# Low-rank embedding, per-token head attention and expert-choice mixture of experts

A Trainium2 kernel in raw Bass, and a series of changes to it. Each change is traced through the code, then its result is given.

With `E` 256, `T` 4096 and `NX` 48, the kernel runs eight chunks of 512 tokens (`NC` 8) through `embed_chunks`, which every engine but gpsimd walks as a software pipeline: step c embeds and normalises chunk c, projects and stores Q, K and V of chunk c − 1, and attends over chunk c − 2. The sync engine bounces Q, K and V through `qkv_dram` and reloads them, Q and V block-diagonally, into two slots of `q_bd`, `k_op` and `v_bd`, which `scores` and `value_product` read. A second phase takes 32 tiles through the output projection, a second norm and the router, and `max`, `max_index` and `match_replace` then pick 128 candidates for each expert in each half of the tokens, which a merge cuts to 128 tokens per expert. A third phase gathers those tokens, applies two weight layers per expert from a ring of twelve slots laid over `big`, and adds the result into `out`. Counting semaphores order the engines, and later phases reuse `work`, `big` and `y_t` through carved views.

## The inputs

The reference program's inputs, by name, type and shape:

~~~text
x: int32 [2, 2048]
L0_tok_A: float32 [50257, 64]
L0_tok_B: float32 [64, 256]
L0_attn_Wq: float32 [256, 256]
L0_attn_bq: float32 [256]
L0_attn_Wk: float32 [256, 256]
L0_attn_bk: float32 [256]
L0_attn_Wv: float32 [256, 256]
L0_attn_bv: float32 [256]
L0_attn_Wo: float32 [256, 256]
L0_attn_bo: float32 [256]
L0_ffn_Wr: float32 [48, 256]
L0_ffn_W1: float32 [48, 4, 256, 256]
L0_ffn_b1: float32 [48, 4, 256]
L0_ffn_W2: float32 [48, 4, 256, 64]
L0_ffn_b2: float32 [48, 4, 64]
~~~

## The kernel

This version passes the check below.

~~~python
from contextlib import ExitStack
import concourse.bass as bass
from concourse import mybir
P = 128
F32 = mybir.dt.float32
BF16 = mybir.dt.bfloat16
I32 = mybir.dt.int32
U32 = mybir.dt.uint32
ALU = mybir.AluOpType
ACT = mybir.ActivationFunctionType
AX = mybir.AxisListType
LN_EPS = 1e-5
LOWEST = -3.0e38
def wait_from_first(eng, sem, count):
    if isinstance(count, int) and count <= 0:
        return
    eng.wait_ge(sem, count)
def tower_kernel(nc, ids, A, B, WqT, WkT, WvT, WoT, bqkv, bo, WrT, W1, b1T, W2, b2, out):
    RANK, E = B.shape
    NX, _, EW = W1.shape
    T = ids.shape[0] * ids.shape[1]
    NB, S = 2, T // 2
    NT = T // P
    H, D = 16, E // 16
    NH2 = E // P
    CH = 512
    TC = CH // P
    NC = T // CH
    QT = S // P
    SUB = 4
    MID = EW // (NH2 * SUB)
    MH = MID // P
    KO = E // SUB
    CAP = int(1.5 * T / NX)
    SCALE = 1.0 / float(D) ** 0.5
    G = CH // 8
    assert CAP == P and NB * NX <= P and NC % 2 == 0 and G == 64 and 8 * D == P and H == D
    h_dram = nc.dram_tensor("h_dram", [T, E], F32).ap()
    qkv_dram = nc.dram_tensor("qkv_dram", [NC, 3, E, CH], F32).ap()
    xn_dram = nc.dram_tensor("xn_dram", [T, E], F32).ap()
    ctx = ExitStack()
    with ctx:
        def sb(name, shape, dt=F32):
            return ctx.enter_context(nc.sbuf_tensor(name, shape, dt))
        def sem(name):
            return ctx.enter_context(nc.semaphore(name))
        big = sb("big", [P, 4 * P * G])
        q_bd = [big[:, n * P * G:(n + 1) * P * G].rearrange("p (m g) -> p m g", g=G) for n in (0, 1)]
        v_bd = [big[:, n * P * G:(n + 1) * P * G].rearrange("p (m g) -> p m g", g=G) for n in (2, 3)]
        WN = EW + SUB * MH * KO
        WB = 4
        WS = 12
        w_slot = [big[:, s * WN:(s + 1) * WN] for s in range(WS)]
        k_op = sb("k_op", [P, 2, H, G])
        y_t = sb("y_t", [P, NH2, NB, H, P])
        work = sb("work", [P, 5760])
        ident = sb("ident", [P, P])
        eps = sb("eps", [P, 1])
        pad = sb("pad", [P, 2])
        ids_sb = sb("ids_sb", [P, NT], I32)
        b_sb = sb("b_sb", [2 * RANK, E])
        bqkv_sb = sb("bqkv_sb", [P, 3 * NH2])
        bo_sb = sb("bo_sb", [P, E])
        wo_sb = sb("wo_sb", [P, NH2, E])
        wr_sb = sb("wr_sb", [P, NH2, NX])
        b1_sb = sb("b1_sb", [P, NX * SUB * MH])
        bn6 = sb("bn6", [P, 2, 6])
        mean_var = sb("mean_var", [P, 2, 2])
        std = sb("std", [P, 2])
        rstd = sb("rstd", [P, 2])
        rows_sb = sb("rows_sb", [P, 2 * TC, RANK])
        def carve(base, at, n):
            return base[:, at:at + n], at + n
        at = 0
        wqkv_sb, at = carve(work, at, 3 * NH2 * E)
        wqkv_sb = wqkv_sb.rearrange("p (w h e) -> p w h e", w=3, h=NH2)
        xnT, at = carve(work, at, 2 * NH2 * CH)
        xnT = xnT.rearrange("p (k h t) -> p k h t", k=2, h=NH2)
        rowsT, at = carve(work, at, P)
        h_sb, at = carve(work, at, 2 * E)
        h_sb = h_sb.rearrange("p (k e) -> p k e", k=2)
        xn, at = carve(work, at, 2 * E)
        xn = xn.rearrange("p (k e) -> p k e", k=2)
        prob = sb("prob", [P, G, H])
        prob_t = sb("prob_t", [P, G * H])
        row_max = sb("row_max", [P, G])
        row_sum = sb("row_sum", [P, G])
        qkv_sb, at = carve(work, at, 2 * CH)
        qkv_sb = qkv_sb.rearrange("p (k t) -> p k t", k=2)
        assert at <= 5760
        at = 0
        res_sb, at = carve(work, at, 2 * E)
        res_sb = res_sb.rearrange("p (k e) -> p k e", k=2)
        h2_sb, at = carve(work, at, 2 * E)
        h2_sb = h2_sb.rearrange("p (k e) -> p k e", k=2)
        xn2, at = carve(work, at, 2 * E)
        xn2 = xn2.rearrange("p (k e) -> p k e", k=2)
        att_sb, at = carve(work, at, 2 * E)
        att_sb = att_sb.rearrange("p (k h r) -> p k h r", k=2, h=NH2)
        xn2T, at = carve(work, at, 2 * E)
        xn2T = xn2T.rearrange("p (k e) -> p k e", k=2)
        logits, at = carve(work, at, S)
        LP = 64 + NX
        assert at <= 5760
        y_flat = y_t[:, :, :, :, :].rearrange("p w b h r -> p (w b h r)")
        at = 0
        top, at = carve(y_flat, at, CAP)
        top_at, at = carve(y_flat, at, CAP)
        top_atf, at = carve(y_flat, at, CAP)
        topT, at = carve(y_flat, at, P)
        topiT, at = carve(y_flat, at, P)
        b2_sb, at = carve(y_flat, at, WB * E)
        b2_sb = b2_sb.rearrange("p (k e) -> p k e", k=WB)
        flip, at = carve(y_flat, at, P)
        first_row, at = carve(y_flat, at, P)
        ones, at = carve(y_flat, at, P)
        sel_mask, at = carve(y_flat, at, NX)
        sel_v, at = carve(y_flat, at, NX)
        sel_max, at = carve(y_flat, at, NX)
        sel_w, at = carve(y_flat, at, NX)
        sel_if, at = carve(y_flat, at, NX)
        sel_rden, at = carve(y_flat, at, NX)
        rev_if, at = carve(y_flat, at, NX)
        tok_idx, at = carve(y_flat, at, NX)
        tok_idx = tok_idx.bitcast(I32)
        at = 0
        xg, at = carve(work, at, 4 * E)
        xg = xg.rearrange("p (k e) -> p k e", k=4)
        xgT, at = carve(work, at, 2 * E)
        xgT = xgT.rearrange("p (k e) -> p k e", k=2)
        act, at = carve(work, at, 2 * SUB * MH * P)
        act = act.rearrange("p (k s t) -> p k s t", k=2, t=P)
        y_sb, at = carve(work, at, 4 * E)
        y_sb = y_sb.rearrange("p (k e) -> p k e", k=4)
        assert at <= 5760
        bank = [ctx.enter_context(nc.psum_tensor(f"bank{i}", [P, CH], F32)) for i in range(4)]
        sc_ps = ctx.enter_context(nc.psum_tensor("sc_ps", [P, 2, CH], F32))
        pt_ps = ctx.enter_context(nc.psum_tensor("pt_ps", [P, 2, CH], F32))
        s_const = sem("s_const")
        s_id = sem("s_id")
        s_zero = sem("s_zero")
        s_ids = sem("s_ids")
        s_w = sem("s_w")
        s_rows = [sem(f"s_rows{k}") for k in range(8)]
        s_rowsT = sem("s_rowsT")
        s_rowsT_sb = sem("s_rowsT_sb")
        s_h = sem("s_h")
        s_h_sb = sem("s_h_sb")
        s_h_st = [sem(f"s_h_st{k}") for k in range(2)]
        s_bn = sem("s_bn")
        s_mv = sem("s_mv")
        s_std = sem("s_std")
        s_rstd = sem("s_rstd")
        s_xn = sem("s_xn")
        s_xT = sem("s_xT")
        s_xT_sb = sem("s_xT_sb")
        s_qkv = sem("s_qkv")
        s_qkv_sb = sem("s_qkv_sb")
        s_qkv_st = [sem(f"s_qkv_st{k}") for k in range(2)]
        s_ops = [sem(f"s_ops{k}") for k in range(2)]
        s_sc = sem("s_sc")
        s_max = sem("s_max")
        s_sub = sem("s_sub")
        s_exp = sem("s_exp")
        s_sum = sem("s_sum")
        s_rsum = sem("s_rsum")
        s_prob = sem("s_prob")
        s_pt = sem("s_pt")
        s_pt_sb = sem("s_pt_sb")
        s_pv = sem("s_pv")
        s_y = sem("s_y")
        t_att = sem("t_att")
        t_res = [sem(f"t_res{k}") for k in range(2)]
        t_o = sem("t_o")
        t_add = sem("t_add")
        t_h2 = sem("t_h2")
        t_h2_st = [sem(f"t_h2_st{k}") for k in range(2)]
        t_bn = sem("t_bn")
        t_mv = sem("t_mv")
        t_std = sem("t_std")
        t_rstd = sem("t_rstd")
        t_xn = sem("t_xn")
        t_xn_st = [sem(f"t_xn_st{k}") for k in range(2)]
        t_xT = sem("t_xT")
        t_xT_sb = sem("t_xT_sb")
        t_lg = sem("t_lg")
        t_lg_sb = sem("t_lg_sb")
        c_fill = sem("c_fill")
        c_top = sem("c_top")
        c_T = sem("c_T")
        c_T_sb = sem("c_T_sb")
        c_rev = sem("c_rev")
        c_dve = sem("c_dve")
        c_exp = sem("c_exp")
        c_sum = sem("c_sum")
        c_done = sem("c_done")
        e_w = [sem(f"e_w{k}") for k in range(WS)]
        e_b2 = [sem(f"e_b2{k}") for k in range(WB)]
        e_xg = [sem(f"e_xg{k}") for k in range(4)]
        e_xgT = sem("e_xgT")
        e_xgT_sb = sem("e_xgT_sb")
        e_h = sem("e_h")
        e_act = sem("e_act")
        e_y = sem("e_y")
        e_yb = sem("e_yb")
        e_y_sb = sem("e_y_sb")
        e_out = sem("e_out")
        block = ctx.enter_context(nc.Block())
        PROJ = ((0,), (1, 2), (3, 4), (5,))
        OPS = 16 * 24
        prob_f = prob[:, :, :].rearrange("p g h -> p (g h)")
        def load_weights(eng, e, s):
            eng.dma_start(w_slot[s][:, 0:EW], W1[bass.ds(e, 1), :, :].rearrange("a p n -> (a p) n")).then_inc(e_w[s], 16)
            eng.dma_start(w_slot[s][:, EW:WN], W2[bass.ds(e, 1), :, :].rearrange("a p n -> (a p) n")).then_inc(e_w[s], 16)
        def embed_chunks(eng, step):
            for c in range(4):
                step(c, c % 2, True, c >= 1, c >= 2)
            with eng.Fori(2, NC // 2) as i:
                for u in range(2):
                    step(2 * i + u, u, True, True, True)
            step(NC, 0, False, True, True)
            step(NC + 1, 1, False, False, True)
        @block.sync
        def _(sp):
            sp.dma_start(ids_sb[:, :], ids).then_inc(s_ids, 16)
            for k in range(2):
                sp.dma_start(b_sb[k * RANK:(k + 1) * RANK, :], B).then_inc(s_w, 16)
            for n, w in enumerate((WqT, WkT, WvT)):
                sp.dma_start(wqkv_sb[:, n, :, :], w.rearrange("(h p) e -> p h e", p=P)).then_inc(s_w, 16)
            sp.dma_start(bqkv_sb[:, :], bqkv).then_inc(s_w, 16)
            sp.dma_start(wo_sb[:, :, :], WoT.rearrange("(h p) e -> p h e", p=P)).then_inc(s_w, 16)
            sp.dma_start(wr_sb[:, :, :], WrT.rearrange("(h p) e -> p h e", p=P)).then_inc(s_w, 16)
            sp.dma_start(bo_sb[:, :], bo.to_broadcast([P, E])).then_inc(s_w, 16)
            sp.dma_start(b1_sb[:, :], b1T).then_inc(s_w, 16)
            h_rows = h_dram.rearrange("(c b t u) e -> c t b u e", b=8, t=8, u=8)
            def store_h(c, j):
                k = j % 2
                sp.wait_ge(s_h_sb, c * TC + j + 1)
                for tt in range(2):
                    if j == TC - 1 and tt == 1:
                        wait_from_first(sp, s_pv, c - 2)
                    sp.dma_start(h_rows[bass.ds(c, 1), 2 * j + tt, :, :, :].rearrange("c b u e -> (c b) u e"),
                                 h_sb[G * tt:G * tt + G, k, :]).then_inc(s_h_st[k], 16)
            def store_qkv(c, n):
                sp.wait_ge(s_qkv_sb, 6 * c + n + 1)
                sp.dma_start(qkv_dram[bass.ds(c, 1), n // 2, (n % 2) * P:(n % 2) * P + P, :]
                             .rearrange("c f t -> (c f) t"), qkv_sb[:, n % 2, :]).then_inc(s_qkv_st[n % 2], 16)
            def load_operands(c, cp):
                sp.wait_ge(s_qkv_st[0], 48 * (c + 1))
                sp.wait_ge(s_qkv_st[1], 48 * (c + 1))
                for t in range(8):
                    r = slice(D * t, D * t + D)
                    src = [qkv_dram[bass.ds(c, 1), w, :, G * t:G * t + G] for w in range(3)]
                    sp.dma_start(q_bd[cp][r, H * t:H * t + H, :], src[0].rearrange("c (h d) g -> (c d) h g", d=D)
                                 ).then_inc(s_ops[cp], 16)
                    sp.dma_start(k_op[r, cp, :, :], src[1].rearrange("c (h d) g -> (c d) h g", d=D)
                                 ).then_inc(s_ops[cp], 16)
                    sp.dma_start(v_bd[cp][r, D * t:D * t + D, :], src[2].rearrange("c (h d) g -> (c h) d g", d=D)
                                 ).then_inc(s_ops[cp], 16)
            def sp_step(c, cp, front, project, attend):
                for j in range(TC):
                    if front:
                        store_h(c, j)
                    if project:
                        for n in PROJ[j]:
                            store_qkv(c - 1, n)
                if project:
                    if isinstance(c, int) and c == 1:
                        sp.wait_ge(s_zero, 4)
                    if not front:
                        sp.wait_ge(s_pv, c - 2)
                    load_operands(c - 1, 1 - cp)
            embed_chunks(sp, sp_step)
            sp.wait_ge(s_pv, NC)
            for s in range(WS):
                sp.dma_start(w_slot[s][:, 0:EW], W1[s, :, :]).then_inc(e_w[s], 16)
                sp.dma_start(w_slot[s][:, EW:WN], W2[s, :, :]).then_inc(e_w[s], 16)
            for k in range(2):
                sp.wait_ge(s_h_st[k], 2 * 16 * NT // 2)
            def load_res(t, k):
                wait_from_first(sp, t_add, t - 1)
                sp.dma_start(res_sb[:, k, :], h_dram[bass.ds(t * P, P), :]).then_inc(t_res[k], 16)
            def store_tile(t, k):
                sp.wait_ge(t_h2, t + 1)
                sp.dma_start(out[bass.ds(t * P, P), :], h2_sb[:, k, :]).then_inc(t_h2_st[k], 16)
                sp.wait_ge(t_xn, t + 1)
                sp.dma_start(xn_dram[bass.ds(t * P, P), :], xn2[:, k, :]).then_inc(t_xn_st[k], 16)
            load_res(0, 0)
            load_res(1, 1)
            with sp.Fori(0, NT // 2 - 1) as i:
                for k in range(2):
                    store_tile(2 * i + k, k)
                    load_res(2 * i + k + 2, k)
            for k in range(2):
                store_tile(NT - 2 + k, k)
            sp.wait_ge(t_att, NT)
            for e in range(WB):
                sp.dma_start(b2_sb[:, e, :], b2[e:e + 1, :].to_broadcast([P, E])).then_inc(e_b2[e], 16)
            def refill(e, s):
                new = sp.snap(e + WS)
                sp.wait_ge(e_y, e + 1)
                load_weights(sp, new, s)
                refill_bias(e, s)
            def refill_bias(e, s):
                sp.wait_ge(e_yb, e + 1)
                sp.dma_start(b2_sb[:, s % WB, :], b2[bass.ds(e + WB, 1), :].to_broadcast([P, E])
                             ).then_inc(e_b2[s % WB], 16)
            with sp.Fori(0, NX // WS - 1) as i:
                for s in range(WS):
                    refill(i * WS + s, s)
            for s in range(WS - WB):
                refill_bias(NX - WS + s, s)
            sp.wait_ge(e_out, 16 * NX)
        @block.gpsimd
        def _(pool):
            pool.memset(ident[:, :], 0.0).then_inc(s_id, 1)
            pool.memset(eps[:, :], LN_EPS).then_inc(s_const, 1)
            pool.wait_ge(s_id, 1)
            pool.affine_select(out=ident[:, :], in_=ident[:, :], compare_op=ALU.not_equal, fill=1.0,
                               base=0, pattern=[[-1, P]], channel_multiplier=1).then_inc(s_const, 1)
            for n in range(2):
                pool.memset(v_bd[n][:, :, :], 0.0).then_inc(s_zero, 1)
            pool.wait_ge(s_ids, 16)
            for t in range(NT):
                k = t % (2 * TC)
                if t >= 2 * TC:
                    pool.wait_ge(s_rowsT, (t - 2 * TC) // 2 + 1)
                pool.indirect_dma_start(out=rows_sb[:, k, :], out_offset=None, in_=A,
                                        in_offset=bass.IndirectOffsetOnAxis(ap=ids_sb[:, t:t + 1], axis=0)
                                        ).then_inc(s_rows[k], 16)
            pool.wait_ge(s_y, 2 * NC)
            def lay_tile(t, b, tt, k):
                wait_from_first(pool, t_o, t - 1)
                pool.tensor_copy(att_sb[:, k, :, :],
                                 y_t[:, :, bass.ds(b, 1), bass.ds(tt, 1), :].rearrange("p h b t r -> p h (b t r)")
                                 ).then_inc(t_att, 1)
            lay_tile(0, 0, 0, 0)
            lay_tile(1, 0, 1, 1)
            with pool.Fori(1, NT // 2) as i:
                for k in range(2):
                    t = 2 * i + k
                    lay_tile(t, t // QT, t % QT, k)
            pool.wait_ge(t_att, NT)
            pool.memset(flip[:, :], 0.0).then_inc(s_id, 1)
            pool.memset(first_row[:, :], 0.0).then_inc(s_id, 1)
            pool.memset(ones[:, :], 1.0).then_inc(s_const, 1)
            pool.wait_ge(s_id, 3)
            pool.affine_select(out=flip[:, :], in_=flip[:, :], compare_op=ALU.not_equal, fill=1.0,
                               base=1 - P, pattern=[[1, P]], channel_multiplier=1).then_inc(s_const, 1)
            pool.affine_select(out=first_row[:, :], in_=first_row[:, :], compare_op=ALU.not_equal, fill=1.0,
                               base=0, pattern=[[0, P]], channel_multiplier=1).then_inc(s_const, 1)
            pool.wait_ge(c_done, 2)
            for k in range(2):
                pool.wait_ge(t_xn_st[k], 16 * NT // 2)
                pool.wait_ge(t_h2_st[k], 16 * NT // 2)
            def fetch(e):
                if e >= 4:
                    pool.wait_ge(e_xgT, e - 3)
                pool.indirect_dma_start(out=xg[:, e % 4, :], out_offset=None, in_=xn_dram,
                                        in_offset=bass.IndirectOffsetOnAxis(ap=tok_idx[:, e:e + 1], axis=0)
                                        ).then_inc(e_xg[e % 4], 16)
            def add_out(e):
                pool.wait_ge(e_y_sb, e + 1)
                if e > 0:
                    pool.wait_ge(e_out, 16 * e)
                pool.indirect_dma_start(out=out, out_offset=bass.IndirectOffsetOnAxis(ap=tok_idx[:, e:e + 1], axis=0),
                                        in_=y_sb[:, e % 4, :], in_offset=None, compute_op=ALU.add).then_inc(e_out, 16)
            for e in range(NX + 2):
                if e < NX:
                    fetch(e)
                if e >= 2:
                    add_out(e - 2)
        @block.tensor
        def _(pe):
            pe.wait_ge(s_const, 2)
            pe.wait_ge(s_w, 16 * 10)
            def embed(t, j, slot, use):
                k = j % 2
                if k == 0:
                    pe.wait_ge(s_rows[slot], 16 * use)
                    pe.wait_ge(s_rows[slot + 1], 16 * use)
                    wait_from_first(pe, s_xT_sb, t - 1)
                    pe.transpose(bank[0][:, 0:P], rows_sb[:, slot:slot + 2, :].rearrange("p k r -> p (k r)"),
                                 ident[:, :]).then_inc(s_rowsT, 1)
                    pe.wait_ge(s_rowsT_sb, t // 2 + 1)
                else:
                    wait_from_first(pe, s_xT_sb, t - 1)
                r = slice(RANK * k, RANK * k + RANK)
                pe.matmul(bank[k][:, 0:E], rowsT[r, :], b_sb[r, :], start=True, stop=True).then_inc(s_h, 1)
            def xn_transpose(t, k):
                pe.wait_ge(s_xn, t + 1)
                for h in range(NH2):
                    last = pe.transpose(bank[k][:, h * P:(h + 1) * P], xn[:, k, h * P:(h + 1) * P], ident[:, :])
                last.then_inc(s_xT, 1)
            def project(c, cp, n):
                if n == 0:
                    pe.wait_ge(s_xT_sb, (c + 1) * TC)
                wait_from_first(pe, s_qkv_sb, 6 * c + n - 1)
                f = (n % 2) * P
                for h in range(NH2):
                    last = pe.matmul(bank[2 + n % 2][:, :], wqkv_sb[:, n // 2, h, f:f + P], xnT[:, cp, h, :],
                                     start=(h == 0), stop=(h == NH2 - 1))
                last.then_inc(s_qkv, 1)
            def scores(c, cp):
                pe.wait_ge(s_ops[cp], OPS * ((c - cp) // 2 + 1))
                wait_from_first(pe, s_y, 2 * c)
                for g in range(G):
                    last = pe.matmul(sc_ps[:, g // 32, (g % 32) * H:(g % 32 + 1) * H], q_bd[cp][:, :, g],
                                     k_op[:, cp, :, g], start=True, stop=True)
                last.then_inc(s_sc, 1)
            def prob_transpose(c):
                pe.wait_ge(s_prob, c + 1)
                wait_from_first(pe, s_pt_sb, c)
                for b in range(8):
                    last = pe.transpose(pt_ps[:, b // 4, (b % 4) * P:(b % 4 + 1) * P], prob_f[:, b * P:(b + 1) * P],
                                        ident[:, :])
                last.then_inc(s_pt, 1)
            def value_product(c, cp):
                pe.wait_ge(s_pt_sb, c + 1)
                for t in range(8):
                    for b in range(8):
                        g = 8 * t + b
                        last = pe.matmul(sc_ps[:, g // 32, (g % 32) * H:(g % 32 + 1) * H], v_bd[cp][:, :, g],
                                         prob_t[:, b * P + t * H:b * P + (t + 1) * H], start=True, stop=True)
                last.then_inc(s_pv, 1)
            def pe_step(c, cp, front, proj, attend):
                if attend:
                    scores(c - 2, cp)
                for j in range(TC):
                    t = c * TC + j
                    if front:
                        embed(t, j, cp * TC + j, (c - cp) // 2 + 1)
                    if j > 0 and front:
                        xn_transpose(t - 1, (j - 1) % 2)
                    if j == 0 and proj:
                        xn_transpose(t - 1, 1)
                    if proj:
                        for n in PROJ[j]:
                            project(c - 1, 1 - cp, n)
                if attend:
                    prob_transpose(c - 2)
                    value_product(c - 2, cp)
            embed_chunks(pe, pe_step)
            pe.wait_ge(s_y, 2 * NC)
            pe.wait_ge(s_qkv_sb, 6 * NC)
            def wo_product(t, k):
                pe.wait_ge(t_att, t + 1)
                wait_from_first(pe, t_add, t - 1)
                for h in range(NH2):
                    last = pe.matmul(bank[2 + k][:, 0:E], att_sb[:, k, h, :], wo_sb[:, h, :],
                                     start=(h == 0), stop=(h == NH2 - 1))
                last.then_inc(t_o, 1)
            def xn2_transpose(t, k):
                pe.wait_ge(t_xn, t + 1)
                wait_from_first(pe, t_xT_sb, t - 1)
                for h in range(NH2):
                    last = pe.transpose(bank[k][:, h * P:(h + 1) * P], xn2[:, k, h * P:(h + 1) * P], ident[:, :])
                last.then_inc(t_xT, 1)
            def router(t, k, b):
                pe.wait_ge(t_xT_sb, t + 1)
                wait_from_first(pe, t_lg_sb, t - 1)
                ps = sc_ps[64 * b:64 * b + NX, k, 0:P]
                for h in range(NH2):
                    last = pe.matmul(ps, wr_sb[:, h, :], xn2T[:, k, h * P:(h + 1) * P],
                                     start=(h == 0), stop=(h == NH2 - 1))
                last.then_inc(t_lg, 1)
            wo_product(0, 0)
            for b in range(NB):
                for t, k in ((b * QT + 1, 1),):
                    wo_product(t, k)
                    xn2_transpose(t - 1, 1 - k)
                    router(t - 1, 1 - k, b)
                with pe.Fori(1, QT // 2) as i:
                    for k in range(2):
                        t = b * QT + 2 * i + k
                        wo_product(t, k)
                        xn2_transpose(t - 1, 1 - k)
                        router(t - 1, 1 - k, b)
                if b == 0:
                    wo_product(QT, 0)
                xn2_transpose((b + 1) * QT - 1, 1)
                router((b + 1) * QT - 1, 1, b)
            pe.wait_ge(t_lg_sb, NT)
            pe.wait_ge(c_top, 2)
            pe.transpose(bank[0][:, 0:LP], top[0:LP, :], ident[0:LP, 0:LP]).then_inc(c_T, 1)
            pe.transpose(bank[1][:, 0:LP], top_atf[0:LP, :], ident[0:LP, 0:LP]).then_inc(c_T, 1)
            pe.wait_ge(s_const, 5)
            pe.wait_ge(c_T_sb, 2)
            pe.matmul(bank[2][:, 0:NX], flip[:, :], topT[:, 64:64 + NX], start=True, stop=True)
            pe.matmul(bank[2][:, 64:64 + NX], flip[:, :], topiT[:, 64:64 + NX], start=True, stop=True)
            pe.matmul(bank[2][:, 128:128 + NX], first_row[:, :], topT[:, 0:NX], start=True, stop=True)
            pe.matmul(bank[2][:, 192:192 + NX], first_row[:, :], topT[:, 64:64 + NX], start=True,
                      stop=True).then_inc(c_rev, 1)
            pe.wait_ge(c_exp, 1)
            pe.matmul(bank[3][:, 0:NX], ones[:, :], sel_w[:, :], start=True, stop=True).then_inc(c_sum, 1)
            pe.wait_ge(c_done, 2)
            h_bank = [sc_ps[:, 0, :], sc_ps[:, 1, :], pt_ps[:, 0, :], pt_ps[:, 1, :]]
            def tokens_transpose(e, k, s):
                pe.wait_ge(e_xg[s], 16 * ((e - s) // 4 + 1))
                wait_from_first(pe, e_xgT_sb, e - 1)
                for h in range(NH2):
                    last = pe.transpose(bank[k][:, h * P:(h + 1) * P], xg[:, s, h * P:(h + 1) * P], ident[:, :])
                last.then_inc(e_xgT, 1)
            def up(e, k, s, w_use):
                pe.wait_ge(e_xgT_sb, e + 1)
                pe.wait_ge(e_w[s], 32 * w_use)
                w1 = w_slot[s][:, 0:EW].rearrange("p (h s m) -> p h s m", h=NH2, s=SUB)
                for half in range(2):
                    wait_from_first(pe, e_act, 2 * e + half - 3)
                    for q in range(4):
                        ss, mh = (4 * half + q) // MH, (4 * half + q) % MH
                        for h in range(NH2):
                            last = pe.matmul(h_bank[2 * k + half][:, q * P:(q + 1) * P], w1[:, h, ss, mh * P:(mh + 1) * P],
                                             xgT[:, k, h * P:(h + 1) * P], start=(h == 0), stop=(h == NH2 - 1))
                    last.then_inc(e_h, 1)
            def down(e, k, s):
                w2 = w_slot[s][:, EW:EW + SUB * MH * KO].rearrange("p (s m k) -> p s m k", s=SUB, m=MH)
                pe.wait_ge(e_act, 2 * e + 2)
                wait_from_first(pe, e_yb, e - 1)
                for ss in range(SUB):
                    for mh in range(MH):
                        last = pe.matmul(bank[2 + k][:, ss * KO:(ss + 1) * KO], act[:, k, MH * ss + mh, :], w2[:, ss, mh, :],
                                         start=(mh == 0), stop=(mh == MH - 1))
                last.then_inc(e_y, 1)
            def expert(e, s, w_use):
                tokens_transpose(e, s % 2, s % 4)
                up(e, s % 2, s, w_use)
                if not (isinstance(e, int) and e == 0):
                    down(e - 1, (s + 1) % 2, (s - 1) % WS)
            for e in range(WS):
                expert(e, e, 1)
            with pe.Fori(1, NX // WS) as i:
                for s in range(WS):
                    expert(WS * i + s, s, i + 1)
            down(NX - 1, 1, WS - 1)
        @block.scalar
        def _(sc):
            def h_copy(c, j):
                t, k = c * TC + j, j % 2
                sc.wait_ge(s_h, t + 1)
                wait_from_first(sc, s_xn, t - 1)
                if not (isinstance(c, int) and c == 0 and j < 2):
                    sc.wait_ge(s_h_st[k], 32 * (c * (TC // 2) + j // 2))
                sc.activation(h_sb[:, k, :], bank[k][:, 0:E], ACT.Identity).then_inc(s_h_sb, 1)
            def root(t, k):
                sc.wait_ge(s_mv, t + 1)
                sc.activation(std[:, k:k + 1], mean_var[:, k, 1:2], ACT.Sqrt, bias=eps[:, :]).then_inc(s_std, 1)
            def xT_copy(c, cp, j):
                sc.wait_ge(s_xT, c * TC + j + 1)
                wait_from_first(sc, s_qkv, 6 * (c - 1))
                sc.activation(xnT[:, cp, :, j * P:(j + 1) * P], bank[j % 2][:, 0:E].rearrange("p (h t) -> p h t", h=NH2),
                              ACT.Identity).then_inc(s_xT_sb, 1)
            def bias_add(c, n):
                k = n % 2
                sc.wait_ge(s_qkv, 6 * c + n + 1)
                if not (isinstance(c, int) and c == 0 and n < 2):
                    sc.wait_ge(s_qkv_st[k], 16 * (3 * c + n // 2))
                src, dst = bank[2 + k][:, :], qkv_sb[:, k, :]
                if n // 2 == 2:
                    src = src.rearrange("p (g u) -> p g u", u=8)
                    dst = dst.rearrange("p (u g) -> p g u", u=8)
                sc.activation(dst, src, ACT.Identity, bias=bqkv_sb[:, n:n + 1]).then_inc(s_qkv_sb, 1)
            def exponentials(c):
                sc.wait_ge(s_sub, c + 1)
                sc.activation(prob[:, :, :], prob[:, :, :], ACT.Exp, scale=SCALE).then_inc(s_exp, 1)
            def prob_t_copy(c):
                sc.wait_ge(s_pt, c + 1)
                wait_from_first(sc, s_pv, c)
                sc.activation(prob_t[:, :], pt_ps[:, :, :].rearrange("p a x -> p (a x)"), ACT.Identity).then_inc(s_pt_sb, 1)
            def y_out(c, batch, part):
                sc.wait_ge(s_pv, c + 1)
                pv = sc_ps[:, :, :].rearrange("p a x -> p (a x)").rearrange("p (t w b h) -> p w b t h", w=2, b=8, h=H)
                yv = y_t[:, :, :, :, :].rearrange("p w b h (c q r) -> p w b c q r h", q=8, r=4)
                for w in range(2):
                    dst = yv[:, w, bass.ds(batch, 1), bass.ds(part, 1), :, :, :].rearrange("p b c q r h -> p (b c q) r h")
                    sc.activation(dst, pv[:, w, :, :, :], ACT.Identity).then_inc(s_y, 1)
            def act_step(c, cp, front, proj, attend):
                for j in range(TC):
                    if front:
                        h_copy(c, j)
                        root(c * TC + j, j % 2)
                    if j > 0 and front:
                        xT_copy(c, cp, j - 1)
                    if j == 0 and proj:
                        xT_copy(c - 1, 1 - cp, TC - 1)
                    if proj:
                        for n in PROJ[j]:
                            bias_add(c - 1, n)
                    if attend and j == 1:
                        exponentials(c - 2)
                if attend:
                    prob_t_copy(c - 2)
                    y_out(c - 2, (c - 2) // (NC // NB), (c - 2) % (NC // NB))
            embed_chunks(sc, act_step)
            def root2(t, k):
                sc.wait_ge(t_mv, t + 1)
                sc.activation(std[:, k:k + 1], mean_var[:, k, 1:2], ACT.Sqrt, bias=eps[:, :]).then_inc(t_std, 1)
            def xn2T_copy(t, k):
                sc.wait_ge(t_xT, t + 1)
                wait_from_first(sc, t_lg, t - 1)
                sc.activation(xn2T[:, k, :], bank[k][:, 0:E], ACT.Identity).then_inc(t_xT_sb, 1)
            def logits_out(t, k, b, tt):
                sc.wait_ge(t_lg, t + 1)
                sc.activation(logits[64 * b:64 * b + NX, bass.ds(tt * P, P)], sc_ps[64 * b:64 * b + NX, k, 0:P],
                              ACT.Identity).then_inc(t_lg_sb, 1)
            sc.wait_ge(c_fill, 1)
            root2(0, 0)
            for b in range(NB):
                root2(b * QT + 1, 1)
                xn2T_copy(b * QT, 0)
                logits_out(b * QT, 0, b, 0)
                with sc.Fori(1, QT // 2) as i:
                    for k in range(2):
                        t = b * QT + 2 * i + k
                        root2(t, k)
                        xn2T_copy(t - 1, 1 - k)
                        logits_out(t - 1, 1 - k, b, 2 * i + k - 1)
                if b == 0:
                    root2(QT, 0)
                xn2T_copy((b + 1) * QT - 1, 1)
                logits_out((b + 1) * QT - 1, 1, b, QT - 1)
            sc.wait_ge(c_dve, 8)
            sc.activation(sel_w[:, :], sel_v[:, :], ACT.Exp).then_inc(c_exp, 1)
            sc.wait_ge(c_done, 2)
            h_bank = [sc_ps[:, 0, :], sc_ps[:, 1, :], pt_ps[:, 0, :], pt_ps[:, 1, :]]
            def gelus(e, k):
                for half in range(2):
                    sc.wait_ge(e_h, 2 * e + half + 1)
                    if half == 0:
                        wait_from_first(sc, e_y, e - 1)
                    for q in range(4):
                        n = 4 * half + q
                        last = sc.activation(act[:, k, n, :], h_bank[2 * k + half][:, q * P:(q + 1) * P], ACT.Gelu,
                                             bias=b1_sb[:, bass.ds(e * SUB * MH + n, 1)])
                    last.then_inc(e_act, 1)
            for e in range(2):
                gelus(e, e)
            with sc.Fori(1, NX // 2) as i:
                for k in range(2):
                    gelus(2 * i + k, k)
        @block.vector
        def _(dve):
            for n in range(2):
                dve.memset(q_bd[n][:, :, :], 0.0).then_inc(s_zero, 1)
            def rowsT_copy(t):
                dve.wait_ge(s_rowsT, t // 2 + 1)
                wait_from_first(dve, s_h, t)
                dve.tensor_copy(rowsT[:, :], bank[0][:, 0:P]).then_inc(s_rowsT_sb, 1)
            def norm(src, dst, k, t, m_bn, m_mv, m_std, m_rstd, m_out):
                dve.bn_stats(bn6[:, k, :], src).then_inc(m_bn, 1)
                dve.wait_ge(m_bn, t + 1)
                dve.memset(pad[:, 0:1], 0.0)
                dve.bn_aggr(mean_var[:, k, :], bn6[:, k, :]).then_inc(m_mv, 1)
                dve.wait_ge(m_std, t + 1)
                dve.reciprocal(rstd[:, k:k + 1], std[:, k:k + 1]).then_inc(m_rstd, 1)
                dve.wait_ge(m_rstd, t + 1)
                dve.tensor_scalar(dst, src, mean_var[:, k, 0:1], rstd[:, k:k + 1], ALU.subtract,
                                  ALU.mult).then_inc(m_out, 1)
            def tile_norm(t, k):
                if k == 0:
                    rowsT_copy(t)
                dve.wait_ge(s_h_sb, t + 1)
                wait_from_first(dve, s_xT, t - 1)
                norm(h_sb[:, k, :], xn[:, k, :], k, t, s_bn, s_mv, s_std, s_rstd, s_xn)
            scores_v = sc_ps[:, :, :].rearrange("p a (g h) -> p (a g) h", h=H)
            def less_max(c):
                dve.wait_ge(s_sc, c + 1)
                dve.tensor_reduce(row_max[:, :], scores_v, axis=AX.X, op=ALU.max).then_inc(s_max, 1)
                dve.wait_ge(s_max, c + 1)
                wait_from_first(dve, s_pt, c)
                dve.tensor_tensor(prob[:, :, :], scores_v, row_max[:, :].unsqueeze(2).to_broadcast([P, G, H]),
                                  ALU.subtract).then_inc(s_sub, 1)
            def probabilities(c):
                dve.wait_ge(s_exp, c + 1)
                dve.tensor_reduce(row_sum[:, :], prob[:, :, :], axis=AX.X, op=ALU.add).then_inc(s_sum, 1)
                dve.wait_ge(s_sum, c + 1)
                dve.reciprocal(row_sum[:, :], row_sum[:, :]).then_inc(s_rsum, 1)
                dve.wait_ge(s_rsum, c + 1)
                dve.tensor_tensor(prob[:, :, :], prob[:, :, :], row_sum[:, :].unsqueeze(2).to_broadcast([P, G, H]),
                                  ALU.mult).then_inc(s_prob, 1)
            def dve_step(c, cp, front, proj, attend):
                for j in range(TC):
                    if front:
                        tile_norm(c * TC + j, j % 2)
                    if attend and j == 0:
                        less_max(c - 2)
                    if attend and j == 2:
                        probabilities(c - 2)
            embed_chunks(dve, dve_step)
            dve.wait_ge(s_pv, NC)
            for k in range(2):
                dve.wait_ge(s_h_st[k], 32 * NT // 2)
            dve.memset(logits[0:64, :], LOWEST).then_inc(c_fill, 1)
            def out_tile(t, k):
                dve.wait_ge(t_o, t + 1)
                dve.wait_ge(t_res[k], 16 * ((t - k) // 2 + 1))
                if not (isinstance(t, int) and t < 2):
                    dve.wait_ge(t_h2_st[k], 16 * ((t - k) // 2))
                dve.tensor_tensor(h2_sb[:, k, :], bank[2 + k][:, 0:E], res_sb[:, k, :], ALU.add).then_inc(t_add, 1)
                dve.wait_ge(t_add, t + 1)
                dve.tensor_tensor(h2_sb[:, k, :], h2_sb[:, k, :], bo_sb[:, :], ALU.add).then_inc(t_h2, 1)
                dve.wait_ge(t_h2, t + 1)
                if not (isinstance(t, int) and t < 2):
                    dve.wait_ge(t_xn_st[k], 16 * ((t - k) // 2))
                wait_from_first(dve, t_xT, t - 1)
                norm(h2_sb[:, k, :], xn2[:, k, :], k, t, t_bn, t_mv, t_std, t_rstd, t_xn)
            for k in range(2):
                out_tile(k, k)
            with dve.Fori(1, NT // 2) as i:
                for k in range(2):
                    out_tile(2 * i + k, k)
            dve.wait_ge(t_lg_sb, NT)
            dve.wait_ge(t_att, NT)
            steps = CAP // 8
            top_u = top_at[:, :].bitcast(U32)
            chain = [0]
            def link(ins):
                chain[0] += 1
                ins.then_inc(c_dve, 1)
                dve.wait_ge(c_dve, chain[0])
            c_max = ctx.enter_context(nc.semaphore("c_max"))
            c_rep = ctx.enter_context(nc.semaphore("c_rep"))
            for n in range(steps):
                eight = top[0:LP, 8 * n:8 * n + 8]
                dve.max(eight, logits[0:LP, :]).then_inc(c_max, 1)
                dve.wait_ge(c_max, n + 1)
                dve.max_index(top_u[0:LP, 8 * n:8 * n + 8], eight, logits[0:LP, :]).then_inc(c_rep, 1)
                dve.match_replace(logits[0:LP, :], eight, logits[0:LP, :], LOWEST).then_inc(c_rep, 1)
                dve.wait_ge(c_rep, 2 * n + 2)
            dve.tensor_copy(top_atf[0:LP, :], top_u[0:LP, :]).then_inc(c_top, 1)
            dve.wait_ge(c_top, 1)
            dve.tensor_scalar(top_atf[64:LP, :], top_atf[64:LP, :], float(S), None, ALU.add).then_inc(c_top, 1)
            dve.wait_ge(c_T, 2)
            dve.tensor_copy(topT[:, 0:LP], bank[0][:, 0:LP]).then_inc(c_T_sb, 1)
            dve.tensor_copy(topiT[:, 0:LP], bank[1][:, 0:LP]).then_inc(c_T_sb, 1)
            dve.wait_ge(c_rev, 1)
            dve.wait_ge(c_T_sb, 2)
            link(dve.tensor_tensor(sel_mask[:, :], bank[2][:, 0:NX], topT[:, 0:NX], ALU.is_le))
            link(dve.tensor_tensor(sel_v[:, :], bank[2][:, 0:NX], topT[:, 0:NX], ALU.max))
            link(dve.tensor_copy(sel_max[:, :], bank[2][:, 128:128 + NX]))
            link(dve.tensor_tensor(sel_max[:, :], sel_max[:, :], bank[2][:, 192:192 + NX], ALU.max))
            link(dve.tensor_copy(rev_if[:, :], bank[2][:, 64:64 + NX]))
            link(dve.tensor_tensor(sel_if[:, :], topiT[:, 0:NX], rev_if[:, :], ALU.subtract))
            link(dve.tensor_tensor(sel_if[:, :], sel_if[:, :], sel_mask[:, :], ALU.mult))
            link(dve.tensor_tensor(sel_v[:, :], sel_v[:, :], sel_max[:, :], ALU.subtract))
            dve.tensor_tensor(tok_idx[:, :], sel_if[:, :], rev_if[:, :], ALU.add).then_inc(c_done, 1)
            dve.wait_ge(c_sum, 1)
            link(dve.reciprocal(sel_rden[:, :], bank[3][:, 0:NX]))
            dve.tensor_tensor(sel_w[:, :], sel_w[:, :], sel_rden[:, :], ALU.mult).then_inc(c_done, 1)
            dve.wait_ge(c_done, 2)
            def xgT_copy(e, k):
                dve.wait_ge(e_xgT, e + 1)
                wait_from_first(dve, e_h, 2 * (e - 1))
                dve.tensor_copy(xgT[:, k, :], bank[k][:, 0:E]).then_inc(e_xgT_sb, 1)
            def y_out(e, k, s, use):
                dve.wait_ge(e_y, e + 1)
                if not (isinstance(e, int) and e < 4):
                    dve.wait_ge(e_out, 16 * (e - 3))
                dve.wait_ge(e_b2[s], 16 * use)
                dve.tensor_tensor(y_sb[:, s, :], bank[2 + k][:, 0:E], b2_sb[:, s, :], ALU.add).then_inc(e_yb, 1)
                dve.wait_ge(e_yb, e + 1)
                dve.tensor_scalar(y_sb[:, s, :], y_sb[:, s, :], sel_w[:, bass.ds(e, 1)], None,
                                  ALU.mult).then_inc(e_y_sb, 1)
            xgT_copy(0, 0)
            for e in range(1, 4):
                xgT_copy(e, e % 2)
                y_out(e - 1, (e - 1) % 2, e - 1, 1)
            with dve.Fori(1, NX // 4) as i:
                for s in range(4):
                    e = 4 * i + s
                    xgT_copy(e, s % 2)
                    y_out(e - 1, (s + 1) % 2, (s + 3) % 4, i + (s > 0))
            y_out(NX - 1, 1, 3, NX // 4)
def kernel(x, L0_tok_A, L0_tok_B, L0_attn_Wq, L0_attn_bq, L0_attn_Wk, L0_attn_bk, L0_attn_Wv, L0_attn_bv,
           L0_attn_Wo, L0_attn_bo, L0_ffn_Wr, L0_ffn_W1, L0_ffn_b1, L0_ffn_W2, L0_ffn_b2):
    import numpy as np
    import concourse.bacc as bacc
    from concourse.bass_utils import run_bass_kernel_spmd
    P_ = 128
    c = np.ascontiguousarray
    x, A, B = np.asarray(x), np.asarray(L0_tok_A), np.asarray(L0_tok_B)
    E = B.shape[1]
    W1, W2 = np.asarray(L0_ffn_W1), np.asarray(L0_ffn_W2)
    NX, SUB, _, MID = W1.shape
    K = W2.shape[3]
    arrays = {
        "ids": c(x.reshape(-1, 8, 4, 2, 8).transpose(3, 1, 4, 0, 2)).reshape(P_, -1),
        "A": c(A), "B": c(B),
        "WqT": c(np.asarray(L0_attn_Wq).T), "WkT": c(np.asarray(L0_attn_Wk).T),
        "WvT": c(np.asarray(L0_attn_Wv).T), "WoT": c(np.asarray(L0_attn_Wo).T),
        "bqkv": c(np.concatenate([np.asarray(v).reshape(-1, P_) for v in (L0_attn_bq, L0_attn_bk, L0_attn_bv)]).T),
        "bo": c(np.asarray(L0_attn_bo).reshape(1, E)),
        "WrT": c(np.asarray(L0_ffn_Wr).T),
        "W1": c(W1.reshape(NX, SUB, E // P_, P_, MID).transpose(0, 3, 2, 1, 4)).reshape(NX, P_, -1),
        "b1T": c(np.asarray(L0_ffn_b1).reshape(-1, P_).T),
        "W2": c(W2.reshape(NX, SUB, MID // P_, P_, K).transpose(0, 3, 1, 2, 4)).reshape(NX, P_, -1),
        "b2": c(np.asarray(L0_ffn_b2).reshape(NX, E)),
    }
    nc = bacc.Bacc("TRN2", target_bir_lowering=False, num_devices=1)
    args = [nc.dram_tensor(n, a.shape, mybir.dt.from_np(a.dtype), kind="ExternalInput").ap() for n, a in arrays.items()]
    args.append(nc.dram_tensor("out", (x.size, E), F32, kind="ExternalOutput").ap())
    tower_kernel(nc, *args)
    r = run_bass_kernel_spmd(nc, [arrays], core_ids=[0])
    return r.results[0]["out"].reshape(*x.shape, E)
~~~

## The check

Each version is built for the chip and then run in the instruction-level simulator with its race detector on. The run must end, and the outputs must be finite and agree with the reference within bounds. A version can fail by a data race (a PSUM bank conflict among them), a semaphore race, a deadlock, NaN or inf, wrong values, a read of memory that it has not written, or a refusal by the build. The simulator fills memory that was never written with NaN and refuses most reads of bytes that still belong to an earlier tile.

## Change 1, to the kernel above

~~~diff
--- before.py
+++ after.py
@@ -213,9 +213,9 @@
             eng.dma_start(w_slot[s][:, 0:EW], W1[bass.ds(e, 1), :, :].rearrange("a p n -> (a p) n")).then_inc(e_w[s], 16)
             eng.dma_start(w_slot[s][:, EW:WN], W2[bass.ds(e, 1), :, :].rearrange("a p n -> (a p) n")).then_inc(e_w[s], 16)
         def embed_chunks(eng, step):
-            for c in range(4):
-                step(c, c % 2, True, c >= 1, c >= 2)
-            with eng.Fori(2, NC // 2) as i:
+            step(0, 0, True, False, False)
+            step(1, 1, True, True, False)
+            with eng.Fori(1, NC // 2) as i:
                 for u in range(2):
                     step(2 * i + u, u, True, True, True)
             step(NC, 0, False, True, True)
@@ -237,8 +237,6 @@
                 k = j % 2
                 sp.wait_ge(s_h_sb, c * TC + j + 1)
                 for tt in range(2):
-                    if j == TC - 1 and tt == 1:
-                        wait_from_first(sp, s_pv, c - 2)
                     sp.dma_start(h_rows[bass.ds(c, 1), 2 * j + tt, :, :, :].rearrange("c b u e -> (c b) u e"),
                                  h_sb[G * tt:G * tt + G, k, :]).then_inc(s_h_st[k], 16)
             def store_qkv(c, n):
@@ -265,10 +263,10 @@
                         for n in PROJ[j]:
                             store_qkv(c - 1, n)
                 if project:
-                    if isinstance(c, int) and c == 1:
+                    if not (isinstance(c, int) and c < 2):
+                        pass
+                    else:
                         sp.wait_ge(s_zero, 4)
-                    if not front:
-                        sp.wait_ge(s_pv, c - 2)
                     load_operands(c - 1, 1 - cp)
             embed_chunks(sp, sp_step)
             sp.wait_ge(s_pv, NC)
~~~

The change moves steps two and three of `embed_chunks` into the `Fori` loop, removes both `s_pv` waits around `load_operands`, and rewrites the `s_zero` condition. Two things are to be checked: whether every `load_operands`, the last included, follows the `value_product` that read the same slot, and whether each wait count and branch stays right when `c` of two or three is a loop value.

In step c, `load_operands(c - 1, 1 - cp)` overwrites the slot of chunk c − 3. It waits for 48·c on both `s_qkv_st` semaphores, that is three stores of 16 per chunk on each. `store_qkv` waits on `s_qkv_sb`, raised by `bias_add(c - 1, n)` in `act_step(c)`. The scalar engine reaches that only after `act_step(c - 1)`, where `y_out` of chunk c − 3 does `sc.wait_ge(s_pv, c + 1)` with its own chunk, a count of c − 2. `s_pv` rises on the last matmul of `value_product`, and matmuls end in program order, so the slot's readers are done. For the last load, chunk 7 over chunk 5, `y_out` has waited for 6.

The rewritten condition takes its `else` at the peeled step 1, where `s_zero` is awaited before the first load. Inside the loop, c of 2 gives counts such as `2 * c` for chunk 0 on `s_y`, or 6·(c − 2) on `s_qkv`: zero, met at once. `scores` asks for 384 for chunks 0 and 1. The tests for chunk 0 in `h_copy` and `bias_add` fall in the peeled steps 0 and 1.

Verdict: it passes the check.

Result: the version passed the check.

## Change 2, to the kernel above

~~~diff
--- before.py
+++ after.py
@@ -372,7 +372,7 @@
                     add_out(e - 2)
         @block.tensor
         def _(pe):
-            pe.wait_ge(s_const, 2)
+            pe.wait_ge(s_const, 5)
             pe.wait_ge(s_w, 16 * 10)
             def embed(t, j, slot, use):
                 k = j % 2
~~~

The change raises the tensor engine's first wait on `s_const` from two to five. Two things are to be checked: whether all five increments of `s_const` can be made before the tensor engine has done any work, and whether `ident` is complete before the first transpose in `embed` reads it.

`s_const` has five increments, all on gpsimd: the `memset` of `eps`, the `affine_select` of `ident`, then the `memset` of `ones` and the `affine_select` of `flip` and of `first_row`. The first two come at the top of its program. Between them and the other three stand the embedding gathers and `pool.wait_ge(s_y, 2 * NC)`. The gathers have `2 * TC` = 8 slots, so t of 0 to 7 issue freely and t = 8 meets `pool.wait_ge(s_rowsT, (t - 2 * TC) // 2 + 1)`, a wait for 1.

`s_rowsT` is raised by the transpose in `embed`, which the tensor engine issues after `pe.wait_ge(s_const, 5)`. The circle is closed: the tensor engine holds at `s_const` 2 of 5, gpsimd holds at `s_rowsT` 0 of 1, and each needs the other. The vector engine's `rowsT_copy` waits for the same `s_rowsT`, and the scalar engine's `h_copy` waits for `s_h` 1, also the tensor engine's.

The second place is in order, since `ident` is among the first two increments. The kernel deadlocks before its first transpose.

Verdict: it deadlocks.

Result: the version deadlocked.

~~~text
DeadlockException: Deadlock detected!
simulate(): machine quiescent with 22 timeline(s) still parked — deadlock:
  core 0 I-1121: parked on SemWait { wait: SyncWait { sync_type: semaphore, id: 113, ant_name: Some("s_rowsT"), wait_mode: sem_ge_imm, wait_value: Some(1), wait_reg: None }, receive_overhead_ns: 8 }
  core 0 I-1710: parked on SemWait { wait: SyncWait { sync_type: semaphore, id: 100, ant_name: Some("s_const"), wait_mode: sem_ge_imm, wait_value: Some(5), wait_reg: None }, receive_overhead_ns: 12 }
  core 0 I-4034: parked on SemWait { wait: SyncWait { sync_type: semaphore, id: 115, ant_name: Some("s_h"), wait_mode: sem_ge_imm, wait_value: Some(1), wait_reg: None }, receive_overhead_ns: 8 }
[cut]
~~~

## Change 3, to the kernel above

~~~diff
--- before.py
+++ after.py
@@ -246,11 +246,16 @@
                 sp.dma_start(qkv_dram[bass.ds(c, 1), n // 2, (n % 2) * P:(n % 2) * P + P, :]
                              .rearrange("c f t -> (c f) t"), qkv_sb[:, n % 2, :]).then_inc(s_qkv_st[n % 2], 16)
             def load_operands(c, cp):
-                sp.wait_ge(s_qkv_st[0], 48 * (c + 1))
-                sp.wait_ge(s_qkv_st[1], 48 * (c + 1))
+                ci = c if isinstance(c, int) else sp.snap(c)
+                landed, used = 48 * (c + 1), c - 1
+                if not isinstance(c, int):
+                    landed, used = sp.snap(landed), sp.snap(used)
+                wait_from_first(sp, s_pv, used)
+                sp.wait_ge(s_qkv_st[0], landed)
+                sp.wait_ge(s_qkv_st[1], landed)
                 for t in range(8):
                     r = slice(D * t, D * t + D)
-                    src = [qkv_dram[bass.ds(c, 1), w, :, G * t:G * t + G] for w in range(3)]
+                    src = [qkv_dram[bass.ds(ci, 1), w, :, G * t:G * t + G] for w in range(3)]
                     sp.dma_start(q_bd[cp][r, H * t:H * t + H, :], src[0].rearrange("c (h d) g -> (c d) h g", d=D)
                                  ).then_inc(s_ops[cp], 16)
                     sp.dma_start(k_op[r, cp, :, :], src[1].rearrange("c (h d) g -> (c d) h g", d=D)
~~~

The change makes `load_operands` wait for `s_pv` at `c - 1` and, in the loop, take its chunk index and wait counts from `sp.snap`. Two things are to be checked: whether `s_pv` can reach that count without the operands this call loads, and whether `ci`, `landed` and `used` hold the current chunk's values in every iteration.

Called with c, `load_operands` runs in step c + 1 and waits for `s_pv` at c − 1, the count after `value_product` of chunk c − 2. That product stands in `pe_step(c)` and reads operands of chunk c − 2, loaded in `sp_step(c - 1)`. Before the call the sync engine has issued `store_qkv(c, 5)`, which needs `project` of chunk c in `pe_step(c + 1)`, behind that `value_product` in the tensor engine's order. The count is therefore reached without chunk c's operands. Calls with c of 0 and 1 give −1 and 0, which `wait_from_first` skips; c = 7 gives 6.

The loop runs i = 2 and 3 with u = 0 and 1, so the calls load chunks 3, 4, 5 and 6. Each call places its own three `sp.snap` in the loop body, taken anew in every iteration. `ci` is then 3 to 6, `landed` 192, 240, 288, 336, and `used` 2 to 5. Each `s_qkv_st` gains 3 × 16 per chunk, so `landed` is exactly chunks 0 to c, and `bass.ds(ci, 1)` picks the chunk that was stored.

Verdict: it passes the check.

Result: the version passed the check.

## Change 4, on top of change 1

~~~diff
--- before.py
+++ after.py
@@ -244,11 +244,16 @@
                 sp.dma_start(qkv_dram[bass.ds(c, 1), n // 2, (n % 2) * P:(n % 2) * P + P, :]
                              .rearrange("c f t -> (c f) t"), qkv_sb[:, n % 2, :]).then_inc(s_qkv_st[n % 2], 16)
             def load_operands(c, cp):
-                sp.wait_ge(s_qkv_st[0], 48 * (c + 1))
-                sp.wait_ge(s_qkv_st[1], 48 * (c + 1))
+                ci = c if isinstance(c, int) else sp.snap(c)
+                landed, used = 48 * (c + 1), c - 1
+                if not isinstance(c, int):
+                    landed, used = sp.snap(landed), sp.snap(used)
+                wait_from_first(sp, s_pv, used)
+                sp.wait_ge(s_qkv_st[0], landed)
+                sp.wait_ge(s_qkv_st[1], landed)
                 for t in range(8):
                     r = slice(D * t, D * t + D)
-                    src = [qkv_dram[bass.ds(c, 1), w, :, G * t:G * t + G] for w in range(3)]
+                    src = [qkv_dram[bass.ds(ci, 1), w, :, G * t:G * t + G] for w in range(3)]
                     sp.dma_start(q_bd[cp][r, H * t:H * t + H, :], src[0].rearrange("c (h d) g -> (c d) h g", d=D)
                                  ).then_inc(s_ops[cp], 16)
                     sp.dma_start(k_op[r, cp, :, :], src[1].rearrange("c (h d) g -> (c d) h g", d=D)
~~~

The change makes `load_operands` wait for `s_pv` at `c - 1` and, in the loop, take its chunk index and wait counts from `sp.snap`. Two things are to be checked: whether `ci`, `landed` and `used` are right from the first loop iteration on, and whether `s_pv` can reach `used` without the operands this call loads.

The loop is `eng.Fori(1, NC // 2)`, and step 2·i + u calls `load_operands` with 2·i + u − 1. At i = 1, u = 0 that is chunk 1: `ci` 1, `landed` 96, `used` 0. At u = 1 it is chunk 2: 2, 144 and 1. At i = 3, u = 1 it is chunk 6: 6, 336 and 5. The three `sp.snap` stand in the body once per call, so each iteration takes its own values. The `used` of 0 is no Python integer, so it reaches `eng.wait_ge`, and a semaphore at zero satisfies it. The peeled calls have integers: chunk 0 with 48 and −1, where `wait_from_first` returns, and chunk 7 with 384 and 6.

For a call with c, `s_pv` at c − 1 means that `value_product` of chunk c − 2 has ended. It stands in `pe_step(c)` on operands loaded in `sp_step(c - 1)`. The call follows `store_qkv(c, 5)`, which depends on `project` of chunk c in `pe_step(c + 1)`, later in the tensor engine's order. The wait is met without the new operands.

Verdict: it passes the check.

Result: the version passed the check.

## Change 5, to the kernel above

~~~diff
--- before.py
+++ after.py
@@ -237,8 +237,6 @@
                 k = j % 2
                 sp.wait_ge(s_h_sb, c * TC + j + 1)
                 for tt in range(2):
-                    if j == TC - 1 and tt == 1:
-                        wait_from_first(sp, s_pv, c - 2)
                     sp.dma_start(h_rows[bass.ds(c, 1), 2 * j + tt, :, :, :].rearrange("c b u e -> (c b) u e"),
                                  h_sb[G * tt:G * tt + G, k, :]).then_inc(s_h_st[k], 16)
             def store_qkv(c, n):
~~~

The change removes from `store_h` the `s_pv` wait that stood before the last store of each chunk. Two things are to be checked: whether `load_operands` writes `q_bd`, `k_op` and `v_bd` only after `value_product` two chunks earlier has read that slot, and whether `s_ops` still counts only complete loads of the chunk that `scores` waits for.

In step c the sync engine issues `store_qkv(c - 1, n)` for six n and then `load_operands(c - 1, 1 - cp)`, which overwrites the slot of chunk c − 3 after 48·c on each `s_qkv_st`. Each store waits on `s_qkv_sb`, raised by `bias_add`, which waits on `s_qkv`, raised by `project(c - 1, ...)` in `pe_step(c)`. `value_product` of chunk c − 3 is the last work of `pe_step(c - 1)`. By the Trainium skill's page "TensorE: Matmul & The Clock Gate", matmuls start and complete in program order, so a counted `project` means that the `scores` and `value_product` of chunk c − 3 have finished reading. Step `NC`, without a front part, also keeps `sp.wait_ge(s_pv, c - 2)`.

A load is 8 × 3 transfers of 16, so 384, the value of `OPS`. `scores` of chunk c waits for `OPS * ((c - cp) // 2 + 1)`. The slot's next load, chunk c + 2, depends on `project` of chunk c + 2, one step after `value_product` of chunk c. Its increments cannot fill the count that `scores` awaits.

Verdict: it passes the check.

Result: the version passed the check.

## Change 6, on top of change 4

~~~diff
--- before.py
+++ after.py
@@ -375,7 +375,7 @@
                     add_out(e - 2)
         @block.tensor
         def _(pe):
-            pe.wait_ge(s_const, 2)
+            pe.wait_ge(s_const, 5)
             pe.wait_ge(s_w, 16 * 10)
             def embed(t, j, slot, use):
                 k = j % 2
~~~

The change has the tensor engine wait for five increments of `s_const`, instead of two, before its first instruction. Two things are to be checked: whether `ident` is finished before `embed` first transposes with it, and whether gpsimd can make all five increments of `s_const` without results that depend on the tensor engine.

`ident` is cleared by `memset`, and its `affine_select` follows `pool.wait_ge(s_id, 1)` and raises `s_const`. With the `memset` of `eps` that makes 2, so a wait for 5 includes a finished `ident`.

The other three increments come from the `memset` of `ones` and the `affine_select` of `flip` and `first_row`, which gpsimd issues after `pool.wait_ge(t_att, NT)`. On its way there it runs the gather loop over `NT` = 32 tiles with eight slots of `rows_sb`. For t = 8 it waits `s_rowsT` for (8 − 8) // 2 + 1 = 1. That semaphore is raised by `pe.transpose(bank[0][:, 0:P], ...)` in `embed`, the tensor engine's first work after its opening waits.

So gpsimd stands at t = 8 with `s_rowsT` at 0 of 1, and the tensor engine stands with `s_const` at 2 of 5. The vector engine waits for the same `s_rowsT`, the scalar engine for `s_h` at 1, and both come from the tensor engine. Nothing moves again: a deadlock, met before the wait on `s_y` that depends on the tensor engine too.

Verdict: it deadlocks.

Result: the version deadlocked.

~~~text
DeadlockException: Deadlock detected!
simulate(): machine quiescent with 22 timeline(s) still parked — deadlock:
  core 0 I-1020: parked on SemWait { wait: SyncWait { sync_type: semaphore, id: 113, ant_name: Some("s_rowsT"), wait_mode: sem_ge_imm, wait_value: Some(1), wait_reg: None }, receive_overhead_ns: 8 }
  core 0 I-1609: parked on SemWait { wait: SyncWait { sync_type: semaphore, id: 100, ant_name: Some("s_const"), wait_mode: sem_ge_imm, wait_value: Some(5), wait_reg: None }, receive_overhead_ns: 12 }
  core 0 I-3559: parked on SemWait { wait: SyncWait { sync_type: semaphore, id: 115, ant_name: Some("s_h"), wait_mode: sem_ge_imm, wait_value: Some(1), wait_reg: None }, receive_overhead_ns: 8 }
[cut]
~~~
